# A change to a kernel

A Trainium2 kernel in raw Bass. Each change is traced through the code before it is run; then its result is given, and at the end why.

## The inputs

From the reference program:

~~~python
kernel_name = 'mk_adj_preln_d4_adj_r2_6d8cc0'
~~~

The reference program's inputs, by name, type and shape:

~~~text
x: float32 [64, 128, 64]
adj: float32 [64, 128, 128]
L1_gnn_W1: float32 [128, 192]
L1_gnn_b1: float32 [192]
L1_gnn_W2: float32 [192, 64]
L1_gnn_b2: float32 [64]
L2_gnn_gamma: float32 [64]
L2_gnn_beta: float32 [64]
L2_gnn_W: float32 [64, 64]
L2_gnn_b: float32 [64]
L3_gnn_W: float32 [64, 64]
L3_gnn_a: float32 [128, 1]
~~~

## The kernel

This version passes the check below. Parts that the changes do not touch are left out, as marked.

~~~python
from contextlib import ExitStack
import concourse.bass as bass
from concourse import mybir
F32 = mybir.dt.float32
BF16 = mybir.dt.bfloat16
ALU = mybir.AluOpType
ACT = mybir.ActivationFunctionType
AX_X = mybir.AxisListType.X
B, N, D, H = 64, 128, 64, 192
GB = 4
NG = B // GB
U = 4
ROUNDS = NG // U
HALF = H // 2
HB = 4
# ... lines 16 to 20 left out
BN_EPS = 1e-5
# ... lines 22 to 24 left out
def layers(nc, x_d, adj_d, w1_d, b1_d, w2_d, b2_d, gamma_d, beta_d, w3_d, b3_d, w4_d, a_d, out_d):
    with ExitStack() as ctx:
        def sb(name, shape, dt=F32):
            return ctx.enter_context(nc.sbuf_tensor(name, shape, dt))
        def sem(name):
            return ctx.enter_context(nc.semaphore(name))
        bank = [ctx.enter_context(nc.psum_tensor(f"bank{i}", [128, 512], F32)) for i in range(8)]
        ident = sb("ident", [N, N])
        negbig_ident = sb("negbig_ident", [N, N], BF16)
        ones_bf = sb("ones_bf", [N, N], BF16)
        ones_f = sb("ones_f", [N, N])
        w1a = sb("w1a", [D, H])
        w1b = sb("w1b", [D, H])
        w_t = sb("w_t", [D + 1, 2, 2, HALF])
# ... lines 39 to 53 stand in the diff
        h2_all = h_t_tile[:].rearrange("p b n -> p (b n)")[:, 0:B * D].rearrange("p (b f) -> p b f", f=D)
        edge_t_all = sb("edge_t_all", [N, B, N], BF16)
        no_edge_t_all = sb("no_edge_t_all", [N, B, N], BF16)
        def each(name, shape, dt=F32):
            return [sb(f"{name}{u}", shape, dt) for u in range(U)]
        abuf = each("abuf", [N, GB, N])
        a_t = each("a_t", [N, GB, N])
        xc = each("xc", [N, GB, D])
        sq = each("sq", [N, GB, D])
        hn = each("hn", [N, GB, D + 1])
        tmp = each("tmp", [N, GB, D])
        stat = each("stat", [N, 13, GB])
# ... lines 66 to 74 left out
        g = [sb(f"g{i}", [N, HB, N], BF16) for i in range(8)]
        count_p = sb("count_p", [N, HALF])
        sum_q = sb("sum_q", [N, HALF])
# ... lines 78 to 101 stand in the diff
        s_x = sem("x_loaded")
        s_a = [sem(f"adj_loaded{u}") for u in range(U)]
        s_const = sem("constants_made")
        s_ident = sem("identity_made")
        s_pool = sem("pool_steps")
        s_wprep = sem("weights_prepared")
        s_dve = sem("vector_steps")
        s_ones = sem("ones_made")
        class Points:
            def __init__(self, prefix, **orders):
                self.at, self.order = {}, {}
                for engine, names in orders.items():
                    sems = [sem(f"{prefix}_{engine}{u}") for u in range(U)]
                    for name in names:
                        self.at[name], self.order[name] = sems, names
            def sem(self, name, u):
                return self.at[name][u]
            def before(self, name, t):
                return t * len(self.order[name]) + self.order[name].index(name) + 1
            def now(self, name, t):
                return (t + 1) * len(self.order[name]) + self.order[name].index(name) + 1
            def start(self, eng, name):
                for s in self.at[name]:
                    eng.sem_inc(s, len(self.order[name]))
        A = Points("p0", vector=("xc1", "v1", "h0_ready", "edges_ready", "a_used", "degree_ready", "xc2", "v2", "h1_ready"),
# ... lines 127 to 154 left out
        s_x2 = sem("x2_ready")
        s_edge0 = sem("edge_phase_prepared")
        s_edge = sem("edge_vector_steps")
# ... lines 158 to 166 stand in the diff
        L_steps = [sem(f"p2_vector_steps{u}") for u in range(U)]
        s_sum = sem("norm_differences")
# ... lines 169 to 174 left out
        s_a2 = [sem(f"adj_loaded_again{u}") for u in range(U)]
        block = ctx.enter_context(nc.Block())
        def own_steps(eng, s, start, per_round=0, rnd=0):
            done = [0]
            def step(ins):
                done[0] += 1
                ins.then_inc(s, 1)
                eng.wait_ge(s, start + per_round * rnd + done[0])
# ... lines 183 to 189 left out
        def in_turn(*programs):
            programs = list(programs)
# ... lines 192 to 199 stand in the diff
                yield
                eng.wait_ge(s, t * per_round + done[0])
            step.done = done
# ... lines 203 to 211 stand in the diff
            for c in range(4):
                nb = B // 4
                sp.dma_start(x_all[:, 1 + c * nb:1 + (c + 1) * nb, :], x_v[:, c * nb:(c + 1) * nb, :]).then_inc(s_x, 16)
                if c == 0:
                    for u in range(U):
                        sp.dma_start(abuf[u][:], adj_v[u]).then_inc(s_a[u], 16)
            with sp.Fori(0, ROUNDS - 1) as t:
                for u in range(U):
                    sp.wait_ge(A.sem("a_used", u), A.now("a_used", t))
                    sp.dma_start(abuf[u][:], adj_v[bass.ds((t + 1) * U + u, 1)].rearrange("o i b k -> (o i) b k")).then_inc(s_a[u], 16)
            def feed(m, half):
                sp.wait_ge(s_zfree_lq, m + 1)
                sp.wait_ge(s_p23, m + 1)
# ... lines 225 to 228 left out
                sp.wait_ge(s_zfree, m + 1)
                n = NOH - 1
                for c in range(3):
                    sp.dma_start(rhs[half][3 * OH + c:3 * OH + c + 1, :, :], parts[half][:, c, 0, :]).then_inc(s_fed[half], 16)
                    sp.dma_start(lq[half][OH * c:OH * (c + 1), n, :],
                                 parts[half][OH * n:OH * (n + 1), c, 1, :]).then_inc(s_fed[half], 16)
            sp.wait_ge(s_const, 1)
# ... lines 236 to 240 left out
            for u in range(U):
                sp.wait_ge(A.sem("a_used", u), A.before("a_used", ROUNDS))
                sp.dma_start(abuf[u][:], adj_v[u]).then_inc(s_a2[u], 16)
            def store(gi, u, t):
                sp.wait_ge(L.sem("out_ready", u), L.now("out_ready", t))
                sp.dma_start(out_v[bass.ds(gi, 1)].rearrange("o j b f -> (o j) b f"), outb[u]).then_inc(s_out[u], 16)
                sp.wait_ge(s_out[u], t * 16 + 16)
# ... lines 248 to 257 stand in the diff
                store(NG - U + u, u, ROUNDS - 1)
            for u in range(U):
                sp.wait_ge(s_out[u], 16 * ROUNDS)
        @block.gpsimd
        def _(pool):
# ... lines 263 to 279 left out
            gp.memset(ones_f[:], 1.0).then_inc(s_const, 1)
            def later_parts_t(m, half):
                pool.wait_ge(s_rest_t, m + 1)
                gp.tensor_tensor(wait_carrier[:], ones_f[:, 0:1], ones_f[:, 0:1], ALU.mult)
# ... lines 284 to 286 left out
            def later_parts_j(m, half):
                pool.wait_ge(s_rest_j, m + 1)
                gp.tensor_tensor(wait_carrier[:], ones_f[:, 0:1], ones_f[:, 0:1], ALU.mult)
# ... lines 290 to 301 left out
        def _(act):
            sc = nc.scalar
            small = [(w1a[:], w1_d[0:D, :]), (w1b[:], w1_d[D:2 * D, :]),
# ... lines 305 to 314 stand in the diff
                return tile.rearrange("p b k -> p (b k)")
            act.sem_inc(s_ga, 2)
            A.start(act, "at_copied")
            L.start(act, "at_copied")
            def first_phase(u, t):
                act.wait_ge(A.sem("edges_ready", u), A.before("edges_ready", t))
                act.wait_ge(A.sem("at_psum", u), A.now("at_psum", t))
                sc.copy(flat(a_t[u][:]), bank[2 * u][:]).then_inc(A.sem("at_copied", u), 1)
                yield
                for k in ("1", "2"):
                    act.wait_ge(A.sem("xc" + k, u), A.now("xc" + k, t))
                    sc.square(sq[u][:], xc[u][:]).then_inc(A.sem("sq" + k, u), 1)
                    yield
                    act.wait_ge(A.sem("v" + k, u), A.now("v" + k, t))
                    sc.sqrt(stat[u][:, 3, :], stat[u][:, 2, :]).then_inc(A.sem("root" + k, u), 1)
                    yield
                    if k == "1":
                        act.wait_ge(A.sem("degree_ready", u), A.now("degree_ready", t))
                        sc.sqrt(stat[u][:, 9, :], stat[u][:, 8, :]).then_inc(A.sem("degree_root", u), 1)
                        yield
                act.wait_ge(A.sem("h1t_psum", u), A.now("h1t_psum", t))
                sc.copy(h_t_all[0:D, bass.ds((t * U + u) * GB, GB), :],
                        bank[2 * u][0:D, :].rearrange("p (b k) -> p b k", b=GB)).then_inc(A.sem("h1t_copied", u), 1)
# ... lines 338 to 340 left out
            def copy_h_t(m, gb):
                act.wait_ge(s_pqj, m)
                sc.copy(h_t[:], h_t_all[:, gb, :]).then_inc(s_ht, 1)
            def first_parts_t(m, half, loaded):
# ... lines 345 to 347 left out
                sc.copy(parts[half][:, 0].rearrange("p a b -> p (a b)"), bank[6][0:HALF, 0:2 * N]).then_inc(s_s1t, 1)
            def first_parts_j(m, half, combined):
# ... lines 350 to 352 left out
                sc.copy(f4[half][:, :, 1], bank[7][:, HALF:2 * HALF]).then_inc(s_s1j, 1)
                if combined is not None:
                    act.wait_ge(s_comb[half], combined)
                sc.copy(p_j[half][:], bank[7][:, 0:HALF]).then_inc(s_pj, 1)
            def copy_hm_t(done):
                act.wait_ge(s_hmt, done)
                sc.copy(hm_t[:].rearrange("p c j -> p (c j)"), bank[6][0:HALF, 2 * N:4 * N]).then_inc(s_hmc, 1)
            act.wait_ge(s_p0, 2)
            for u in range(U):
                act.wait_ge(A.sem("h1t_copied", u), A.before("h1t_copied", ROUNDS))
            sc.copy(h_t[:], h_t_all[:, 0, :]).then_inc(s_ht, 1)
# ... lines 364 to 366 left out
            with act.Fori(0, B) as b:
                for n in range(2 * QB):
# ... lines 369 to 377 left out
                    if n % 2:
                        act.wait_ge(s_za, b * QB + n // 2 + 1)
                        sc.activation(g[n % 8][:].rearrange("p h j -> p (h j)"), bank[n % 4][:], ACT.Sign).then_inc(s_ga, 1)
            copy_hm_t(B + 1)
            for c in range(4):
                act.wait_ge(s_sum, c + 1)
                sc.square(scratch[1][:, c * 1024:(c + 1) * 1024], scratch[0][:, c * 1024:(c + 1) * 1024]).then_inc(s_sq, 1)
            act.wait_ge(s_var, 1)
            sc.sqrt(norm_stat[:, 3, :], norm_stat[:, 2, :]).then_inc(s_root, 1)
            for c in range(4):
                act.wait_ge(s_sum, 4 + c + 1)
# ... lines 389 to 400 stand in the diff
                yield
# ... lines 402 to 415 stand in the diff
                    last = sc.activation(pairs[u][:, i, :], bank[2 * u][:, N * i:N * (i + 1)], ACT.Identity,
                                         bias=stat[u][:, 12, i:i + 1])
                last.then_inc(L.sem("e_copied", u), 1)
                yield
                act.wait_ge(L.sem("max_ready", u), L.now("max_ready", t))
                for i in range(GB):
                    last = sc.activation(pairs[u][:, i, :], no_edge[u][:, i, :], ACT.Exp, bias=stat[u][:, 9, i:i + 1],
                                         accum_out=stat[u][:, 10, i:i + 1])
                last.then_inc(L.sem("exp_done", u), 1)
                yield
                act.wait_ge(L.sem("pt_psum", u), L.now("pt_psum", t))
                sc.copy(flat(probs_t[u]), bank[2 * u + 1][:]).then_inc(L.sem("pt_copied", u), 1)
                yield
# ... lines 429 to 436 stand in the diff
            A.start(pe, "at_psum")
            L.start(pe, "at_psum")
            def first_phase(u, t):
                pe.wait_ge(A.sem("h1t_copied", u), A.before("h1t_copied", t))
# ... lines 441 to 443 left out
                last.then_inc(A.sem("at_psum", u), 1)
                yield
                pe.wait_ge(A.sem("edges_ready", u), A.now("edges_ready", t))
                pe.wait_ge(A.sem("at_copied", u), A.now("at_copied", t))
# ... lines 448 to 454 left out
                last.then_inc(A.sem("l0_psum", u), 1)
                yield
                pe.wait_ge(A.sem("h1_ready", u), A.now("h1_ready", t))
# ... lines 458 to 460 left out
                last.then_inc(A.sem("h1t_psum", u), 1)
                yield
            pe.wait_ge(s_ident, 1)
            pe.wait_ge(s_ones, 1)
# ... lines 465 to 477 stand in the diff
                    pe.wait_ge(s_rest_t, m)
                for k in range(2):
                    last = te.matmul(bank[6][0:HALF, N * k:N * (k + 1)], w_t[:, half, k, :], h_t_all[:, gb, :],
# ... lines 481 to 486 left out
            def edge_out_t(done, rests):
                pe.wait_ge(s_comb[1], done)
# ... lines 489 to 492 left out
            def edge_out(done, rests):
                pe.wait_ge(s_hmc, done)
# ... lines 495 to 558 left out
            for n in range(2 * QB - LAG, 2 * QB):
                masked_sum(n, B - 1)
# ... lines 561 to 574 stand in the diff
                    last = te.transpose(bank[2 * u][:, N * i:N * (i + 1)], abuf[u][:, i, :], ident[:])
                last.then_inc(L.sem("at_psum", u), 1)
                yield
# ... lines 578 to 591 stand in the diff
                pe.wait_ge(L.sem("y_ready", u), L.now("y_ready", t))
                for i in range(GB):
# ... lines 594 to 612 stand in the diff
                    last = te.transpose(bank[2 * u + 1][:, N * i:N * (i + 1)], pairs[u][:, i, :], ident[:])
                last.then_inc(L.sem("pt_psum", u), 1)
                yield
                pe.wait_ge(L.sem("pt_copied", u), L.now("pt_copied", t))
                for i in range(GB):
# ... lines 618 to 625 stand in the diff
            def bc(col, n=D, m=GB):
                return col.rearrange("p (b o) -> p b o", o=1).broadcast_to([N, m, n])
            def inverse_root(step, v, root, r, t, u, out):
                yield from step(ve.reciprocal(r, root))
                yield from step(ve.tensor_tensor(t, r, r, ALU.mult))
# ... lines 631 to 637 stand in the diff
                yield from step(ve.tensor_scalar(st[:, 1, :], st[:, 0, :], 1.0 / D, None, ALU.mult))
                ve.tensor_tensor(xc[u][:], x, bc(st[:, 1, :]), ALU.subtract).then_inc(points.sem("xc" + k, u), 1)
                yield
                dve.wait_ge(points.sem("sq" + k, u), points.now("sq" + k, t))
                yield from step(ve.tensor_reduce(st[:, 0, :], sq[u][:], AX_X, ALU.add))
                ve.tensor_scalar(st[:, 2, :], st[:, 0, :], 1.0 / D, LN_EPS, ALU.mult, ALU.add).then_inc(points.sem("v" + k, u), 1)
                yield
# ... lines 645 to 651 stand in the diff
                    pass
            def waiting(step):
                def run(ins):
                    step(ins)
# ... lines 656 to 669 stand in the diff
            ve.tensor_tensor(w_j[0:D, :, 0, :], wa, wb, ALU.add)
            step(ve.tensor_scalar(w_j[0:D, :, 1, :], wb, -1.0, None, ALU.mult))
            for c in range(2):
                by_block, before = (w_j[:, i].rearrange("p k (a o h) -> p k a o h", o=2, h=HB) for i in (c, 0))
# ... lines 674 to 703 left out
            ve.memset(x_all[:, 0, :], 0.0).then_inc(s_p0, 1)
            def first_phase(u, t):
                step = piecewise(dve, A_steps[u], V_P0, t)
# ... lines 707 to 713 stand in the diff
                ve.tensor_scalar(no_edge_t_all[:, bass.ds((t * U + u) * GB, GB), :], a_t[u][:], 0.0, None, ALU.is_le)\
                    .then_inc(A.sem("edges_ready", u), 1)
                yield
                dve.wait_ge(A.sem("at_psum", u), A.now("at_psum", t))
                ve.memset(st[:, 11, :], 0.0).then_inc(A.sem("a_used", u), 1)
                dve.wait_ge(A.sem("l0_psum", u), A.now("l0_psum", t))
                sums = bank[2 * u + 1][:, 0:GB * (D + 1)].rearrange("p (b f) -> p b f", b=GB)
                ve.tensor_copy(st[:, 8, :], sums[:, :, D]).then_inc(A.sem("degree_ready", u), 1)
                yield
                yield from step(ve.tensor_scalar(st[:, 10, :], sums[:, :, D], 1.0, None, ALU.max))
                yield from step(ve.reciprocal(st[:, 6, :], st[:, 10, :]))
# ... lines 725 to 731 stand in the diff
                yield from inverse_root(step, st[:, 8, :], st[:, 9, :], st[:, 4, :], st[:, 5, :], st[:, 6, :],
                                        degree_roots[:, 0, bass.ds((t * U + u) * GB, GB)])
                ve.tensor_tensor(degree_roots[:, 1, bass.ds((t * U + u) * GB, GB)],
                                 degree_roots[:, 0, bass.ds((t * U + u) * GB, GB)], st[:, 8, :], ALU.mult)
                ve.tensor_tensor(x, x, tmp[u][:], ALU.add).then_inc(A_steps[u], 1)
                step.done[0] += 1
                dve.wait_ge(A_steps[u], t * V_P0 + step.done[0])
# ... lines 739 to 742 left out
            dve.wait_ge(A.sem("h1t_copied", 2), A.before("h1t_copied", ROUNDS))
            for i in (4, 5):
# ... lines 745 to 755 stand in the diff
                    dve.wait_ge(s_p23, m)
                ve.tensor_tensor(rest_t[:].rearrange("p a b -> p (a b)"), bank[6][0:HALF, 0:2 * N],
# ... lines 758 to 764 left out
            def combine(step, half, done):
                r = bank[4 + half][:, 0:4 * HALF].rearrange("p (h c) -> p h c", c=4)
                dve.wait_ge(s_r[half], done)
                if half == 0:
                    dve.wait_ge(s_hmt, done)
                ve.tensor_tensor(count_p[:], r[:, :, 0], p_j[half][:], ALU.mult)
                step(ve.tensor_reduce(sum_q[:], r[:, :, 1:4], AX_X, ALU.add))
                ve.tensor_tensor(hm[:, half, :], count_p[:], sum_q[:], ALU.add).then_inc(s_comb[half], 1)
            def add_edge_out(slot, done):
                dve.wait_ge(s_y, done)
                x = x_all[:, slot, :]
                ve.tensor_tensor(x, x, bank[7][:, 2 * HALF:2 * HALF + D], ALU.add).then_inc(s_x2, 1)
# ... lines 777 to 779 left out
            with dve.Fori(0, B) as b:
                step = own_steps(dve, s_edge, 0, 2, b)
                for n in range(2 * QB):
# ... lines 783 to 791 left out
                    if not n % 2:
                        dve.wait_ge(s_zd, b * QB + n // 2 + 1)
                        ve.scalar_tensor_tensor(out=g[n % 8][:], in0=bank[n % 4][:].rearrange("p (h j) -> p h j", h=HB),
                                                scalar=0.0, in1=edge_t_all[:, bass.ds(b, 1), :].broadcast_to([N, HB, N]),
                                                op0=ALU.is_gt, op1=ALU.mult).then_inc(s_gd, 1)
# ... lines 797 to 799 left out
            dve.wait_ge(s_x2, B + 1)
            for i in range(2):
                dve.wait_ge(s_fed[i], 16 * 12 * (B + 1))
# ... lines 803 to 819 left out
            ve.tensor_scalar(ns[:, 2, :], ns[:, 0, :], 1.0 / D, LN_EPS, ALU.mult, ALU.add).then_inc(s_var, 1)
            dve.wait_ge(s_var, 1)
            dve.wait_ge(s_root, 1)
            whole(inverse_root(run, ns[:, 2, :], ns[:, 3, :], ns[:, 4, :], ns[:, 5, :], ns[:, 6, :], ns[:, 7, :]))
            for c, qs in enumerate(quarters):
# ... lines 825 to 833 stand in the diff
                ve.tensor_tensor(chunk(0, c), h2_all[:, qs, :],
                                 bn_mean_bc[:].rearrange("p (o f) -> p o f", o=1).broadcast_to([N, B // 4, D]),
                                 ALU.subtract).then_inc(s_sum, 1)
            for c in range(4):
# ... lines 838 to 866 stand in the diff
                dve.wait_ge(L.sem("x_psum", u), L.now("x_psum", t))
                yield from step(ve.tensor_tensor(xl[u], bank[2 * u][:, 0:GB * D].rearrange("p (b f) -> p b f", b=GB),
                                                 cb3[:].rearrange("p (o f) -> p o f", o=1).broadcast_to([N, GB, D]), ALU.add))
                ve.tensor_tensor(yl[u], xl[u], bc(degree_roots[:, 0, bass.ds((t * U + u) * GB, GB)]), ALU.mult)\
                    .then_inc(L.sem("y_ready", u), 1)
                yield
                dve.wait_ge(L.sem("ay_psum", u), L.now("ay_psum", t))
                yield from step(ve.tensor_tensor(tmp[u][:], bank[2 * u + 1][:, 0:GB * D].rearrange("p (b f) -> p b f", b=GB),
                                                 bc(degree_roots[:, 1, bass.ds((t * U + u) * GB, GB)]), ALU.mult))
                yield from step(ve.tensor_tensor(xc[u][:], xl[u], tmp[u][:], ALU.subtract))
# ... lines 877 to 890 stand in the diff
                yield from step(ve.tensor_tensor(xl[u], bank[2 * u][:, 0:GB * D].rearrange("p (b f) -> p b f", b=GB),
                                                 bc(st[:, 8, :]), ALU.mult))
                ve.tensor_scalar(tmp[u][:], xl[u], 0.0, None, ALU.min).then_inc(L.sem("att_scaled", u), 1)
                yield from step(ve.scalar_tensor_tensor(out=xc[u][:], in0=xl[u], scalar=0.0, in1=x, op0=ALU.max, op1=ALU.add))
                dve.wait_ge(L.sem("elu_exp", u), L.now("elu_exp", t))
                dve.wait_ge(s_out_free[u], t + 1)
# ... lines 897 to 904 stand in the diff
    import numpy as np
    import concourse.bacc as bacc
# ... lines 907 to 909 left out
    for name in _INS:
        a = np.ascontiguousarray(inputs[name])
        arrays[f"in_{name}"] = a
        args.append(nc.dram_tensor(f"in_{name}", a.shape, mybir.dt.from_np(a.dtype), kind="ExternalInput").ap())
# ... lines 914 to 917 left out
~~~

## The check

Each version is built for the chip and then run in the instruction-level simulator with its race detector on. The run must end, and the outputs must be finite and agree with the reference within bounds. A version can fail by a data race, a semaphore race, a deadlock, NaN or inf, wrong values, a read of memory that it has not written, or a refusal by the build. The simulator fills memory that was never written with NaN and refuses most reads of bytes that still belong to an earlier tile.

## Change 1, to the kernel above

~~~diff
--- before.py
+++ after.py
@@ -39,15 +39,15 @@
         w_j = sb("w_j", [D + 1, 2, 2, HALF])
         w2 = sb("w2", [HALF, 2, D])
         b2_bc = sb("b2_bc", [N, D])
-        gamma_c = sb("gamma_c", [D, 1])
-        beta_c = sb("beta_c", [D, 1])
-        w3 = sb("w3", [D, D])
+        gamma_c = sb("gamma_c", [2 * D, 1])
+        beta_c = sb("beta_c", [2 * D, 1])
+        w3 = sb("w3", [2 * D, D])
         b3_bc = sb("b3_bc", [N, D])
-        w4a = sb("w4a", [D, D + 1])
-        w4 = w4a[:, 0:D]
-        w4_t = sb("w4_t", [D, D])
+        w4 = sb("w4", [2 * D, D])
+        w4_pair = sb("w4_pair", [2 * D, 2, D + 1])
+        w4_t = sb("w4_t", [D, 2, D])
         a_c = sb("a_c", [D, 2])
-        wa2_bc = sb("wa2_bc", [D, N])
+        wa2_pair = sb("wa2_pair", [2 * D, 2, N])
         x_all = sb("x_all", [N, B + 1, D])
         h_t_tile = sb("h_t_tile", [N, B + 1, N])
         h_t_all = h_t_tile[0:D + 1]
@@ -78,24 +78,25 @@
         hm = sb("hm", [N, 2, HALF])
         hm_t = sb("hm_t", [HALF, 2, N])
         wait_carrier = sb("wait_carrier", [N, 1])
-        bn_part = sb("bn_part", [N, D])
+        bn_part = sb("bn_part", [N, 2, D])
         bn_parts = sb("bn_parts", [N, 4, D])
         ones_col = sb("ones_col", [N, 1], BF16)
         bn_mean_bc = sb("bn_mean_bc", [N, D])
-        bn_mean_c = sb("bn_mean_c", [D, 1])
-        bn_v = sb("bn_v", [D, 8])
-        ws3 = sb("ws3", [D, D])
+        bn_mean_c = sb("bn_mean_c", [2 * D, 1])
+        bn_v = sb("bn_v", [2 * D, 8])
+        ws3_pair = sb("ws3_pair", [2 * D, 2, D])
         shift_bc = sb("shift_bc", [D, N])
         cb3 = sb("cb3", [N, D])
         norm_stat = sb("norm_stat", [N, 8, B])
         scratch = [rhs[i][:].rearrange("p h j -> p (h j)").bitcast(F32) for i in range(2)]
-        def late(start, width, rows=N):
+        def late(start, width, graphs=GB):
             tiles = []
             for u in range(U):
                 first = (u // 2) * (GB * (4 * N + 4 * D)) + start
-                tiles.append(scratch[u % 2][0:rows, first:first + GB * width].rearrange("p (b k) -> p b k", b=GB))
+                tiles.append(scratch[u % 2][:, first:first + graphs * width].rearrange("p (b k) -> p b k", b=graphs))
             return tiles
-        no_edge, pairs, logits, h2_t = late(0, N), late(GB * N, N), late(GB * N * 2, N), late(GB * N * 3, N, D)
+        no_edge, pairs, logits, h2_t = late(0, N), late(GB * N, N), late(GB * N * 2, N), late(GB * N * 3, N, GB // 2)
+        h2_h3 = late(GB * N * 3 + GB // 2 * N, D)
         probs_t, h3_t = logits, h2_t
         xl, yl, wh, outb = (late(GB * (N * 4 + D * i), D) for i in range(4))
         s_w = sem("weights_loaded")
@@ -158,9 +159,9 @@
         s_bn = sem("bn_vector")
         s_bnp = sem("bn_psum")
         s_bna = sem("bn_scalar")
-        L = Points("p2", vector=("h2_ready", "a_used", "y_ready", "xc", "v", "h3_ready", "max_ready",
+        L = Points("p2", vector=("a_used", "y_ready", "xc", "v", "h3_ready", "max_ready",
                                  "att_scaled", "out_ready"),
-                   scalar=("at_copied", "dt_copied", "sq", "root", "h3t_copied", "term1_copied", "wh_copied", "e_copied", "exp_done", "pt_copied",
+                   scalar=("h2_ready", "at_copied", "dt_copied", "sq", "root", "h3t_copied", "term1_copied", "wh_copied", "e_copied", "exp_done", "pt_copied",
                            "elu_exp"),
                    tensor=("at_psum", "dt_psum", "x_psum", "ay_psum", "h3t_psum", "wh_psum", "e_psum", "pt_psum",
                            "att_psum"))
@@ -192,8 +193,8 @@
             while programs:
                 programs = [p for p in programs if next(p, self_done) is not self_done]
         self_done = object()
-        def piecewise(eng, s, per_round, t):
-            done = [0]
+        def piecewise(eng, s, per_round, t, first=0):
+            done = [first]
             def step(ins):
                 done[0] += 1
                 ins.then_inc(s, 1)
@@ -203,9 +204,11 @@
             return step
         adj_v = adj_d.rearrange("(g b) i k -> g i b k", b=GB)
         out_v = out_d.rearrange("(g b) j f -> g j b f", b=GB)
+        W_LOADS = 16
         V_LN = 8
         V_P0 = 2 * V_LN + 11
-        V_P2 = V_LN + 11
+        V_L2 = V_LN + 6
+        V_P2 = V_L2 + 5
         @block.sync
         def _(sp):
             x_v = x_d.rearrange("b j f -> j b f")
@@ -248,10 +251,13 @@
                 sp.sem_inc(s_out_free[u], 1)
             for u in range(U):
                 sp.sem_inc(s_out_free[u], 1)
+            def load_again(u, t):
+                sp.wait_ge(L.sem("a_used", u), L.now("a_used", t))
+                sp.dma_start(abuf[u][:], adj_v[bass.ds((t + 1) * U + u, 1)].rearrange("o i b k -> (o i) b k")).then_inc(s_a2[u], 16)
             with sp.Fori(0, ROUNDS - 1) as t:
-                for u in range(U):
-                    sp.wait_ge(L.sem("a_used", u), L.now("a_used", t))
-                    sp.dma_start(abuf[u][:], adj_v[bass.ds((t + 1) * U + u, 1)].rearrange("o i b k -> (o i) b k")).then_inc(s_a2[u], 16)
+                for first in (0, 2):
+                    for u in (first, first + 1):
+                        load_again(u, t)
                 for u in range(U):
                     store(t * U + u, u, t)
             for u in range(U):
@@ -305,10 +311,12 @@
                      (w_j[D:D + 1, :, 0, :], b1_d.rearrange("(o c h) -> o c h", o=1, c=2)),
                      (w2[:], w2_d.rearrange("(c h) o -> h c o", c=2)),
                      (b2_bc[:], b2_d.rearrange("(o f) -> o f", o=1).broadcast_to([N, D])),
-                     (gamma_c[:], gamma_d.rearrange("(f o) -> f o", o=1)),
-                     (beta_c[:], beta_d.rearrange("(f o) -> f o", o=1)),
-                     (w3[:], w3_d), (b3_bc[:], b3_d.rearrange("(o f) -> o f", o=1).broadcast_to([N, D])),
-                     (w4, w4_d), (a_c[:, 0:1], a_d[0:D, :]), (a_c[:, 1:2], a_d[D:2 * D, :])]
+                     (b3_bc[:], b3_d.rearrange("(o f) -> o f", o=1).broadcast_to([N, D])),
+                     (a_c[:, 0:1], a_d[0:D, :]), (a_c[:, 1:2], a_d[D:2 * D, :])]
+            for half in (slice(0, D), slice(D, 2 * D)):
+                small += [(gamma_c[half], gamma_d.rearrange("(f o) -> f o", o=1)),
+                          (beta_c[half], beta_d.rearrange("(f o) -> f o", o=1)), (w3[half], w3_d), (w4[half], w4_d)]
+            assert len(small) == W_LOADS
             for dst, src in small:
                 act.dma_start(dst, src).then_inc(s_w, 16)
             def flat(tile):
@@ -389,12 +397,17 @@
                 sc.square(scratch[1][:, c * 1024:(c + 1) * 1024], scratch[0][:, c * 1024:(c + 1) * 1024]).then_inc(s_sq, 1)
             act.wait_ge(s_bn, 4)
             sc.activation(bn_v[:, 1:2], bn_v[:, 0:1], ACT.Sqrt).then_inc(s_bna, 1)
-            def last_phase(u, t):
+            def second_layer(u, t):
+                act.wait_ge(L.sem("h3t_psum", u), L.before("h3t_psum", t))
+                sc.copy(h2_h3[u], h2_all[:, bass.ds((t * U + u) * GB, GB), :]).then_inc(L.sem("h2_ready", u), 1)
+                yield
                 act.wait_ge(L.sem("at_psum", u), L.now("at_psum", t))
                 sc.copy(flat(a_t[u][:]), bank[2 * u][:]).then_inc(L.sem("at_copied", u), 1)
                 yield
                 act.wait_ge(L.sem("dt_psum", u), L.now("dt_psum", t))
-                sc.copy(flat(h2_t[u]), bank[2 * u + 1][0:D, :]).then_inc(L.sem("dt_copied", u), 1)
+                sc.copy(flat(h2_t[u]), bank[2 * u + 1][:, 0:2 * N]).then_inc(L.sem("dt_copied", u), 1)
+                yield
+                yield
                 yield
                 act.wait_ge(L.sem("xc", u), L.now("xc", t))
                 sc.square(sq[u][:], xc[u][:]).then_inc(L.sem("sq", u), 1)
@@ -402,14 +415,14 @@
                 act.wait_ge(L.sem("v", u), L.now("v", t))
                 sc.sqrt(stat[u][:, 3, :], stat[u][:, 2, :]).then_inc(L.sem("root", u), 1)
                 yield
+            def attention(u, t):
                 act.wait_ge(L.sem("h3t_psum", u), L.now("h3t_psum", t))
-                sc.copy(flat(h3_t[u]), bank[2 * u][0:D, :]).then_inc(L.sem("h3t_copied", u), 1)
+                sc.copy(flat(h3_t[u]), bank[2 * u][:, 0:2 * N]).then_inc(L.sem("h3t_copied", u), 1)
                 yield
                 act.wait_ge(L.sem("wh_psum", u), L.now("wh_psum", t))
                 products = bank[2 * u + 1][:, 0:GB * (D + 1)].rearrange("p (b f) -> p b f", b=GB)
                 sc.copy(stat[u][:, 12, :], products[:, :, D]).then_inc(L.sem("term1_copied", u), 1)
                 sc.copy(wh[u], products[:, :, 0:D]).then_inc(L.sem("wh_copied", u), 1)
-                yield
                 act.wait_ge(L.sem("term1_copied", u), L.now("term1_copied", t))
                 act.wait_ge(L.sem("e_psum", u), L.now("e_psum", t))
                 for i in range(GB):
@@ -429,8 +442,12 @@
                 act.wait_ge(L.sem("att_scaled", u), L.now("att_scaled", t))
                 sc.activation(yl[u], tmp[u][:], ACT.Exp).then_inc(L.sem("elu_exp", u), 1)
                 yield
-            with act.Fori(0, ROUNDS) as t:
-                in_turn(*(last_phase(u, t) for u in range(U)))
+            in_turn(second_layer(0, 0), second_layer(1, 0))
+            in_turn(second_layer(2, 0), second_layer(3, 0), attention(0, 0), attention(1, 0))
+            with act.Fori(1, ROUNDS) as t:
+                in_turn(second_layer(0, t), second_layer(1, t), attention(2, t - 1), attention(3, t - 1))
+                in_turn(second_layer(2, t), second_layer(3, t), attention(0, t), attention(1, t))
+            in_turn(attention(2, ROUNDS - 1), attention(3, ROUNDS - 1))
         @block.tensor
         def _(pe):
             te = nc.tensor
@@ -465,13 +482,13 @@
             with pe.Fori(0, ROUNDS) as t:
                 in_turn(*(first_phase(u, t) for u in range(U)))
             pe.wait_ge(s_const, 1)
-            pe.wait_ge(s_w, 16 * 12)
+            pe.wait_ge(s_w, 16 * W_LOADS)
             for u in range(U):
                 pe.wait_ge(A.sem("h1t_copied", u), A.before("h1t_copied", ROUNDS))
             pe.wait_ge(s_p0, 1)
-            te.transpose(bank[0][0:D, 0:D], w4, ident[0:D, 0:D]).then_inc(s_bnp, 1)
+            te.transpose(bank[0][0:D, 0:D], w4[0:D, :], ident[0:D, 0:D]).then_inc(s_bnp, 1)
             pe.wait_ge(s_wprep, 1)
-            te.matmul(bank[0][0:D, 64:66], w4_t[:], a_c[:], start=True, stop=True).then_inc(s_bnp, 1)
+            te.matmul(bank[0][:, 64:66], w4_t[:].rearrange("p o f -> p (o f)"), a_c[:], start=True, stop=True).then_inc(s_bnp, 1)
             pe.wait_ge(s_wprep, 2)
             def project_t(m, half, gb):
                 if m is not None:
@@ -561,14 +578,15 @@
             edge_out_t(B + 1, 2 * B + 2)
             edge_out(B + 1, 2 * B + 1)
             pe.wait_ge(s_bn, 1)
-            te.matmul(bank[0][:, 0:D], ones_f[:], bn_part[:], start=True, stop=True)
-            te.matmul(bank[0][0:D, 64:65], bn_part[:], ones_f[:, 0:1], start=True, stop=True).then_inc(s_bnp, 1)
+            sums = bn_part[:].rearrange("p o f -> p (o f)")
+            te.matmul(bank[0][:, 0:D], ones_f[:], bn_part[:, 0, :], start=True, stop=True)
+            te.matmul(bank[0][:, 64:65], sums, ones_f[:, 0:1], start=True, stop=True).then_inc(s_bnp, 1)
             pe.wait_ge(s_bn, 3)
-            te.matmul(bank[0][0:D, 64:65], bn_part[:], ones_f[:, 0:1], start=True, stop=True).then_inc(s_bnp, 1)
+            te.matmul(bank[0][:, 64:65], sums, ones_f[:, 0:1], start=True, stop=True).then_inc(s_bnp, 1)
             pe.wait_ge(s_bn, 5)
-            te.matmul(bank[1][:, 0:D], shift_bc[:], w3[:], start=True, stop=True).then_inc(s_bnp, 1)
+            te.matmul(bank[1][:, 0:D], shift_bc[:], w3[0:D, :], start=True, stop=True).then_inc(s_bnp, 1)
             pe.wait_ge(s_bn, 6)
-            def last_phase(u, t):
+            def second_layer(u, t):
                 pe.wait_ge(L.sem("att_scaled", u), L.before("att_scaled", t))
                 pe.wait_ge(s_a2[u], t * 16 + 16)
                 for i in range(GB):
@@ -578,14 +596,15 @@
                 pe.wait_ge(L.sem("pt_copied", u), L.before("pt_copied", t))
                 pe.wait_ge(L.sem("h2_ready", u), L.now("h2_ready", t))
                 te.matmul(bank[2 * u + 1][:, 511:512], ident[:], ones_f[:, 0:1], start=True, stop=True)
-                for i in range(GB):
-                    last = te.transpose(bank[2 * u + 1][0:D, N * i:N * (i + 1)], hn[u][:, i, 0:D], ident[:])
+                for i in range(GB // 2):
+                    last = te.transpose(bank[2 * u + 1][:, N * i:N * (i + 1)], h2_h3[u][:, 2 * i:2 * i + 2, :].rearrange("p o f -> p (o f)"), ident[:])
                 last.then_inc(L.sem("dt_psum", u), 1)
                 yield
                 pe.wait_ge(L.sem("at_copied", u), L.now("at_copied", t))
                 pe.wait_ge(L.sem("dt_copied", u), L.now("dt_copied", t))
-                for i in range(GB):
-                    last = te.matmul(bank[2 * u][:, D * i:D * (i + 1)], h2_t[u][:, i, :], ws3[:], start=True, stop=True)
+                for i in range(GB // 2):
+                    last = te.matmul(bank[2 * u][:, 2 * D * i:2 * D * (i + 1)], h2_t[u][:, i, :],
+                                     ws3_pair[:].rearrange("p o f -> p (o f)"), start=True, stop=True)
                 last.then_inc(L.sem("x_psum", u), 1)
                 yield
                 pe.wait_ge(L.sem("at_copied", u), L.now("at_copied", t))
@@ -594,19 +613,22 @@
                     last = te.matmul(bank[2 * u + 1][:, D * i:D * (i + 1)], a_t[u][:, i, :], yl[u][:, i, :], start=True, stop=True)
                 last.then_inc(L.sem("ay_psum", u), 1)
                 yield
+            def attention(u, t):
                 pe.wait_ge(L.sem("h3_ready", u), L.now("h3_ready", t))
                 te.matmul(bank[2 * u][:, 511:512], ident[:], ones_f[:, 0:1], start=True, stop=True)
-                for i in range(GB):
-                    last = te.transpose(bank[2 * u][0:D, N * i:N * (i + 1)], hn[u][:, i, 0:D], ident[:])
+                for i in range(GB // 2):
+                    last = te.transpose(bank[2 * u][:, N * i:N * (i + 1)], h2_h3[u][:, 2 * i:2 * i + 2, :].rearrange("p o f -> p (o f)"), ident[:])
                 last.then_inc(L.sem("h3t_psum", u), 1)
                 yield
                 pe.wait_ge(L.sem("h3t_copied", u), L.now("h3t_copied", t))
-                for i in range(GB):
-                    last = te.matmul(bank[2 * u + 1][:, (D + 1) * i:(D + 1) * (i + 1)], h3_t[u][:, i, :], w4a[:],
-                                     start=True, stop=True)
+                for i in range(GB // 2):
+                    last = te.matmul(bank[2 * u + 1][:, 2 * (D + 1) * i:2 * (D + 1) * (i + 1)], h3_t[u][:, i, :],
+                                     w4_pair[:].rearrange("p o f -> p (o f)"), start=True, stop=True)
                 last.then_inc(L.sem("wh_psum", u), 1)
-                te.matmul(bank[2 * u][:], wa2_bc[:], h3_t[u].rearrange("p b k -> p (b k)"),
-                          start=True, stop=True).then_inc(L.sem("e_psum", u), 1)
+                for k in range(2):
+                    last = te.matmul(bank[2 * u][:].rearrange("p (i o k) -> p i o k", o=2, k=N)[:, :, k, :], wa2_pair[:, k, :],
+                                     h3_t[u], start=True, stop=True)
+                last.then_inc(L.sem("e_psum", u), 1)
                 yield
                 pe.wait_ge(L.sem("exp_done", u), L.now("exp_done", t))
                 for i in range(GB):
@@ -618,8 +640,12 @@
                     last = te.matmul(bank[2 * u][:, D * i:D * (i + 1)], probs_t[u][:, i, :], wh[u][:, i, :], start=True, stop=True)
                 last.then_inc(L.sem("att_psum", u), 1)
                 yield
-            with pe.Fori(0, ROUNDS) as t:
-                in_turn(*(last_phase(u, t) for u in range(U)))
+            in_turn(second_layer(0, 0), second_layer(1, 0))
+            in_turn(second_layer(2, 0), second_layer(3, 0), attention(0, 0), attention(1, 0))
+            with pe.Fori(1, ROUNDS) as t:
+                in_turn(second_layer(0, t), second_layer(1, t), attention(2, t - 1), attention(3, t - 1))
+                in_turn(second_layer(2, t), second_layer(3, t), attention(0, t), attention(1, t))
+            in_turn(attention(2, ROUNDS - 1), attention(3, ROUNDS - 1))
         @block.vector
         def _(dve):
             ve = nc.vector
@@ -631,7 +657,7 @@
                 yield from step(ve.tensor_tensor(u, t, v, ALU.mult))
                 yield from step(ve.tensor_scalar(t, u, -0.5, 1.5, ALU.mult, ALU.add))
                 yield from step(ve.tensor_tensor(out, r, t, ALU.mult))
-            def norm_relu(step, x, u, t, points, k, done):
+            def norm_relu(step, x, out, u, t, points, k, done):
                 st = stat[u]
                 ve.memset(st[:, 11, :], 0.0)
                 yield from step(ve.tensor_reduce(st[:, 0, :], x, AX_X, ALU.add))
@@ -645,7 +671,7 @@
                 dve.wait_ge(points.sem("v" + k, u), points.now("v" + k, t))
                 dve.wait_ge(points.sem("root" + k, u), points.now("root" + k, t))
                 yield from inverse_root(step, st[:, 2, :], st[:, 3, :], st[:, 4, :], st[:, 5, :], st[:, 6, :], st[:, 7, :])
-                ve.scalar_tensor_tensor(out=hn[u][:, :, 0:D], in0=xc[u][:], scalar=0.0, in1=bc(st[:, 7, :]),
+                ve.scalar_tensor_tensor(out=out, in0=xc[u][:], scalar=0.0, in1=bc(st[:, 7, :]),
                                         op0=ALU.max, op1=ALU.mult).then_inc(points.sem(done, u), 1)
             def whole(program):
                 for _ in program:
@@ -656,14 +682,14 @@
                     return iter(())
                 return run
             A.start(dve, "xc1")
-            L.start(dve, "xc")
+            L.start(dve, "a_used")
             dve.sem_inc(s_comb[0], 1)
             dve.sem_inc(s_gd, 2)
             for u in range(U):
                 ve.memset(hn[u][:, :, D:D + 1], 1.0)
             ve.memset(ones_col[:], 1.0).then_inc(s_ones, 1)
             step = own_steps(dve, s_dve, 0)
-            dve.wait_ge(s_w, 16 * 12)
+            dve.wait_ge(s_w, 16 * W_LOADS)
             wa = w1a[:].rearrange("p (c h) -> p c h", c=2)
             wb = w1b[:].rearrange("p (c h) -> p c h", c=2)
             ve.memset(w_j[D:D + 1, :, 1, :], 0.0)
@@ -707,7 +733,7 @@
                 st = stat[u]
                 x = x_all[:, bass.ds((t * U + u) * GB + 1, GB), :]
                 dve.wait_ge(A.sem("h1t_psum", u), A.before("h1t_psum", t))
-                yield from norm_relu(step, x, u, t, A, "1", "h0_ready")
+                yield from norm_relu(step, x, hn[u][:, :, 0:D], u, t, A, "1", "h0_ready")
                 yield
                 dve.wait_ge(A.sem("at_copied", u), A.now("at_copied", t))
                 ve.tensor_scalar(edge_t_all[:, bass.ds((t * U + u) * GB, GB), :], a_t[u][:], 0.0, None, ALU.is_gt)
@@ -725,7 +751,7 @@
                 yield from step(ve.tensor_tensor(tmp[u][:], sums[:, :, 0:D], bc(st[:, 6, :]), ALU.mult))
                 yield from step(ve.tensor_tensor(x, x, tmp[u][:], ALU.add))
                 yield from step(ve.tensor_copy(st[:, 10, :], bank[2 * u + 1][:, GB * (D + 1):GB * (D + 2)]))
-                yield from norm_relu(step, x, u, t, A, "2", "h1_ready")
+                yield from norm_relu(step, x, hn[u][:, :, 0:D], u, t, A, "2", "h1_ready")
                 ve.tensor_tensor(tmp[u][:], b2_bc[:].rearrange("p (o f) -> p o f", o=1).broadcast_to([N, GB, D]),
                                  bc(st[:, 10, :]), ALU.mult)
                 dve.wait_ge(A.sem("degree_root", u), A.now("degree_root", t))
@@ -745,11 +771,19 @@
                 step(ve.memset(bank[i][:], 0.0))
             ve.memset(stat[0][:, 11, :], 0.0).then_inc(s_p0, 1)
             dve.wait_ge(s_bnp, 1)
-            ve.tensor_copy(w4_t[:], bank[0][0:D, 0:D]).then_inc(s_wprep, 1)
+            ve.memset(w4_pair[:], 0.0)
+            ve.memset(wa2_pair[:], 0.0)
+            ve.memset(ws3_pair[:], 0.0)
+            for k in range(2):
+                last = ve.tensor_copy(w4_t[:, k, :], bank[0][0:D, 0:D])
+            last.then_inc(s_wprep, 1)
             dve.wait_ge(s_bnp, 2)
-            step(ve.tensor_copy(bn_v[:, 0:2], bank[0][0:D, 64:66]))
-            ve.tensor_copy(w4a[:, D:D + 1], bn_v[:, 0:1])
-            ve.tensor_copy(wa2_bc[:], bn_v[:, 1:2].broadcast_to([D, N])).then_inc(s_wprep, 1)
+            step(ve.tensor_copy(bn_v[:, 0:2], bank[0][:, 64:66]))
+            for k, half in enumerate((slice(0, D), slice(D, 2 * D))):
+                ve.tensor_copy(w4_pair[half, k, 0:D], w4[half])
+                ve.tensor_copy(w4_pair[half, k, D:D + 1], bn_v[half, 0:1])
+                last = ve.tensor_copy(wa2_pair[half, k, :], bn_v[half, 1:2].broadcast_to([D, N]))
+            last.then_inc(s_wprep, 1)
             def rests_t(m, half):
                 dve.wait_ge(s_s1t, m + 1)
                 if not isinstance(m, int) or m:
@@ -825,9 +859,10 @@
                 last = ve.scalar_tensor_tensor(out=h2_all[:, qs, :], in0=chunk(0, c), scalar=0.0,
                                                in1=bc(ns[:, 7, qs], D, B // 4), op0=ALU.max, op1=ALU.mult)
             step(last)
-            ve.tensor_reduce(bn_part[:], h2_all[:].rearrange("p b f -> p f b"), AX_X, ALU.add).then_inc(s_bn, 1)
+            step(ve.tensor_reduce(bn_part[:, 0, :], h2_all[:].rearrange("p b f -> p f b"), AX_X, ALU.add))
+            ve.tensor_copy(bn_part[:, 1, :], bn_part[:, 0, :]).then_inc(s_bn, 1)
             dve.wait_ge(s_bnp, 3)
-            ve.tensor_scalar(bn_mean_c[:], bank[0][0:D, 64:65], 1.0 / (B * N), None, ALU.mult)
+            ve.tensor_scalar(bn_mean_c[:], bank[0][:, 64:65], 1.0 / (B * N), None, ALU.mult)
             ve.tensor_scalar(bn_mean_bc[:], bank[0][:, 0:D], 1.0 / (B * N), None, ALU.mult).then_inc(s_bn, 1)
             dve.wait_ge(s_bn, 2)
             for c, qs in enumerate(quarters):
@@ -838,29 +873,30 @@
                 dve.wait_ge(s_sq, 4 + c + 1)
                 last = ve.tensor_reduce(bn_parts[:, c, :], chunk(1, c).rearrange("p b f -> p f b"), AX_X, ALU.add)
             step(last)
-            ve.tensor_reduce(bn_part[:], bn_parts[:].rearrange("p c f -> p f c"), AX_X, ALU.add).then_inc(s_bn, 1)
+            step(ve.tensor_reduce(bn_part[:, 0, :], bn_parts[:].rearrange("p c f -> p f c"), AX_X, ALU.add))
+            ve.tensor_copy(bn_part[:, 1, :], bn_part[:, 0, :]).then_inc(s_bn, 1)
             dve.wait_ge(s_bnp, 4)
-            ve.tensor_scalar(bn_v[:, 0:1], bank[0][0:D, 64:65], 1.0 / (B * N), BN_EPS, ALU.mult, ALU.add).then_inc(s_bn, 1)
+            ve.tensor_scalar(bn_v[:, 0:1], bank[0][:, 64:65], 1.0 / (B * N), BN_EPS, ALU.mult, ALU.add).then_inc(s_bn, 1)
             dve.wait_ge(s_bna, 1)
             dve.wait_ge(s_bn, 4)
             whole(inverse_root(run, bn_v[:, 0:1], bn_v[:, 1:2], bn_v[:, 2:3], bn_v[:, 3:4], bn_v[:, 4:5], bn_v[:, 5:6]))
             step(ve.tensor_tensor(bn_v[:, 6:7], bn_v[:, 5:6], gamma_c[:], ALU.mult))
             step(ve.tensor_tensor(bn_v[:, 7:8], bn_mean_c[:], bn_v[:, 6:7], ALU.mult))
             step(ve.tensor_tensor(bn_v[:, 0:1], beta_c[:], bn_v[:, 7:8], ALU.subtract))
-            ve.tensor_scalar(ws3[:], w3[:], bn_v[:, 6:7], None, ALU.mult)
-            ve.tensor_copy(shift_bc[:], bn_v[:, 0:1].broadcast_to([D, N])).then_inc(s_bn, 1)
+            for k, half in enumerate((slice(0, D), slice(D, 2 * D))):
+                ve.tensor_scalar(ws3_pair[half, k, :], w3[half], bn_v[half, 6:7], None, ALU.mult)
+            ve.tensor_copy(shift_bc[:], bn_v[0:D, 0:1].broadcast_to([D, N])).then_inc(s_bn, 1)
             dve.wait_ge(s_bnp, 5)
             ve.tensor_tensor(cb3[:], bank[1][:, 0:D], b3_bc[:], ALU.add).then_inc(s_bn, 1)
             dve.wait_ge(s_bn, 6)
-            def last_phase(u, t):
+            def second_layer(u, t):
                 step = piecewise(dve, L_steps[u], V_P2, t)
                 st = stat[u]
                 x = x_all[:, bass.ds((t * U + u) * GB + 1, GB), :]
-                dve.wait_ge(L.sem("h3t_psum", u), L.before("h3t_psum", t))
-                ve.tensor_copy(hn[u][:, :, 0:D], h2_all[:, bass.ds((t * U + u) * GB, GB), :])
-                ve.memset(st[:, 11, :], 0.0).then_inc(L.sem("h2_ready", u), 1)
                 dve.wait_ge(s_a2[u], t * 16 + 16)
                 yield from step(ve.tensor_scalar(no_edge[u], abuf[u][:], 0.0, NEG_INF, ALU.is_le, ALU.mult))
+                yield
+                yield
                 dve.wait_ge(L.sem("at_psum", u), L.now("at_psum", t))
                 ve.memset(st[:, 11, :], 0.0).then_inc(L.sem("a_used", u), 1)
                 yield
@@ -877,14 +913,20 @@
                 yield from step(ve.scalar_tensor_tensor(out=tmp[u][:], in0=xc[u][:], scalar=LEAK2, in1=xc[u][:],
                                                         op0=ALU.mult, op1=ALU.max))
                 yield from step(ve.tensor_tensor(x, x, tmp[u][:], ALU.add))
-                yield from norm_relu(step, x, u, t, L, "", "h3_ready")
-                yield
+                yield from norm_relu(step, x, h2_h3[u], u, t, L, "", "h3_ready")
+                assert step.done[0] == V_L2, step.done
+                yield
+            def attention(u, t):
+                step = piecewise(dve, L_steps[u], V_P2, t, V_L2)
+                st = stat[u]
+                x = x_all[:, bass.ds((t * U + u) * GB + 1, GB), :]
                 dve.wait_ge(L.sem("e_copied", u), L.now("e_copied", t))
                 yield from step(ve.scalar_tensor_tensor(out=logits[u], in0=pairs[u], scalar=LEAK3, in1=pairs[u],
                                                         op0=ALU.mult, op1=ALU.max))
                 yield from step(ve.tensor_tensor(no_edge[u], logits[u], no_edge[u], ALU.add))
                 ve.tensor_reduce(st[:, 9, :], no_edge[u], AX_X, ALU.max, negate=True).then_inc(L.sem("max_ready", u), 1)
-                yield
+                for _ in range(4):
+                    yield
                 dve.wait_ge(L.sem("exp_done", u), L.now("exp_done", t))
                 yield from step(ve.reciprocal(st[:, 8, :], st[:, 10, :]))
                 dve.wait_ge(L.sem("att_psum", u), L.now("att_psum", t))
@@ -897,8 +939,12 @@
                 ve.scalar_tensor_tensor(out=outb[u], in0=yl[u], scalar=-1.0, in1=xc[u][:], op0=ALU.add,
                                         op1=ALU.add).then_inc(L.sem("out_ready", u), 1)
                 assert step.done[0] == V_P2, step.done
-            with dve.Fori(0, ROUNDS) as t:
-                in_turn(*(last_phase(u, t) for u in range(U)))
+            in_turn(second_layer(0, 0), second_layer(1, 0))
+            in_turn(second_layer(2, 0), second_layer(3, 0), attention(0, 0), attention(1, 0))
+            with dve.Fori(1, ROUNDS) as t:
+                in_turn(second_layer(0, t), second_layer(1, t), attention(2, t - 1), attention(3, t - 1))
+                in_turn(second_layer(2, t), second_layer(3, t), attention(0, t), attention(1, t))
+            in_turn(attention(2, ROUNDS - 1), attention(3, ROUNDS - 1))
 _INS = ['x', 'adj', 'L1_gnn_W1', 'L1_gnn_b1', 'L1_gnn_W2', 'L1_gnn_b2', 'L2_gnn_gamma', 'L2_gnn_beta',
         'L2_gnn_W', 'L2_gnn_b', 'L3_gnn_W', 'L3_gnn_a']
 def kernel(**inputs):
~~~

### Trace

1. Hunks in order:
- 39: gamma_c, beta_c, w3 and w4 get 128 rows. New w4_pair, w4_t [D,2,D], wa2_pair.
- 78: bn_part [N,2,D], 128-row bn_mean_c and bn_v, ws3_pair. `late` takes `graphs`; h2_t has 2 slabs, new h2_h3.
- 158: h2_ready moves from the vector points to the scalar points.
- 192/203: piecewise `first`; W_LOADS, V_L2.
- 248: SP load_again.
- 305: 16 weight loads.
- 389-429: ACT split into second_layer and attention, with a skewed schedule.
- 465-618: PE likewise, with pair matmuls.
- 631-897: DVE likewise, norm_relu `out`, pair weights, bn on 128 rows.

2. Load count. Unpaired entries: w1a, w1b, w_j, w2, b2_bc, b3_bc and two of a_c, so 8. The loop adds 4 per half, so 16. `assert len(small) == W_LOADS` holds, and both printed waits use 16*16. Waits in omitted lines cannot be judged.

3. Scratch layout, in floats within a u slot of GB*(4*128+4*64)=3072. h2_t starts at 1536 and is 2*128=256 wide. h2_h3 starts at 1536+256=1792 and is 4*64=256 wide, ending at 2048, where xl begins. No overlap. u=2,3 end at 6144.

4. Space: growth is w4 +516, w4_t +256, wa2 +512, ws3 +256, bn_part +256 bytes, about 1.8 KB. The total cannot be formed, because rhs, lq and others are in omitted lines.

5. Pair weights. Are the zero blocks written before the copies? `ve.memset(w4_pair[:], 0.0)` and its two neighbours precede the w4_t copies, whose last increments s_wprep. PE waits for that before its second s_bnp increment, and DVE waits `s_bnp, 2` before `w4_pair[half, k, 0:D]`. So the memsets are ordered before the overlapping writes. ws3_pair is filled much later. PE reads of w4_pair and wa2_pair come after `s_wprep, 2`; those of ws3_pair after s_bn 5 and 6.
The matmul `bank[0][:, 64:66]` with w4_t flattened to [64,128] gives W4·a on rows 0..63 and again on 64..127. All 128 rows of bn_v[:,0:2] are therefore written, and bn_v[half] starts in the same quadrant as its destination.

6. Pair shapes. Transposing h2_h3[:, 2i:2i+2] as [128,128] puts graph 2i on partitions 0..63 and 2i+1 on 64..127. x: block-diagonal ws3_pair gives columns 128i+64o = D*(2i+o), as DVE reads them. wh: 130i+65o = 65*(2i+o), as `products` reads. e: `[:, :, k, :]` selects columns 256i+128k = N*(2i+k); wa2_pair[:,k,:] is non-zero only on half k. Output [128,2,128] matches moving h3_t [128,2,128] in one bank. The second start clears bits, not data (the Trainium skill, PSUM), and neither matmul accumulates. All correct.

7. Batch norm. `step(reduce)` waits before the copy to bn_part[:,1,:], and s_bn 1 and 3 sit on the copy. PE reads after them; the rewrite of bn_part comes after s_bnp 3. The mean and variance columns get 128 rows. shift_bc uses rows 0..63 with w3[0:D]. s_bn still runs 1..6.

8. Semaphore values. Vector has 8 points, scalar 12, tensor 9. ACT increments h2_ready, at_copied, dt_copied, sq, root, then h3t_copied, term1, wh, e_copied, exp_done, pt_copied, elu_exp: list order. DVE: a_used, y_ready, xc, v, h3_ready, max_ready, att_scaled, out_ready: list order; starting by "a_used" adds 8. Round 0 `before("h3t_psum")` waits 5 with 9 present. Round 1 waits 14, which is round 0's increment.
Each u alternates second_layer and attention: u=0 within one iteration, u=2 with attention(2,t-1) before second_layer(2,t). At t=1 attention(2,0), at t=3 attention(2,2), the tail does attention(2,3).

9. DVE step counts. second_layer: no_edge, xl, tmp, xc, tmp, x = 6, and norm_relu 3+5 = 8, so 14 = V_L2. attention: logits, no_edge, reciprocal, xl, xc = 5, so 19 = V_P2. Both asserts hold, and L_steps waits run t*19+1..19.

10. Does ACT's new write to h2_h3 race? Round 0: ACT has waited `s_bn, 4`. That follows DVE's reductions of scratch, DVE's s_fed waits, and PE's s_bnp 4 after all edge matmuls. h2_all is written before s_bn 1. Later rounds: the wait on h3t_psum of round t-1 means PE has read h3, and PE had waited h3_ready, so DVE's write is done. DVE's h3 write in round t follows its waits on x_psum and ay_psum, hence after the dt transposes. Ordered on both sides.

11. h2_t/h3_t: dt_copied overwrites h3_t of t-1, whose last reader is the e matmul; ACT waited e_psum in attention t-1. h3t_copied overwrites h2_t after h3t_psum, later on PE than x_psum.

12. Banks: at_psum into 2u waits att_scaled of t-1; dt into 2u+1 waits pt_copied; x waits at_copied; ay waits behind dt_copied; h3t waits h3_ready, after DVE read x and ay. wh follows h3t_copied; e in bank 2u likewise. pt waits exp_done, after the wh copies; att waits pt_copied, after e_copied. Every reuse has its wait.

13. Deadlock from the new interleaving? Take the group S2,S3,T0,T1. PE segments: at, h3t, dt, wh+e, x, pt, ay, att. ACT: h2, h3t copy, at copy, e copy, dt copy, exp, pt copy, elu, then sq, root. DVE S: no_edge at trip 0, at_psum at 3, x_psum at 4, y_ready at 5, ay_psum at 6, xc at 12, sq at 13, root at 15, h3_ready at 20. DVE T: e_copied at 0, max_ready at 2, exp_done at 6, att_psum at 7, att_scaled at 8, elu_exp at 9.
Run: h2_ready, at, h3t, dt, wh/e all go without DVE, so e_copied arrives. DVE reaches max_ready at trip 2, before x_psum. ACT does exp after dt_copied; PE x, then pt. DVE y_ready at trip 5 frees ay, then att follows pt_copied; DVE 6,7,8 pass, elu_exp frees 9. ACT's sq wants xc at 12, and DVE blocks on sq only at 13, both tiles having issued xc. No cycle.

14. SP. Iteration t loads round t+1 for u=0..3 before stores of t. out_ready(2,t) comes in DVE's next iteration beside second_layer(0,t+1), whose s_a2 load is already issued. s_out_free for (0,t) needs store(0,t-1), whose predecessors are all earlier out_ready and a_used. abuf reuse waits a_used, after at_psum and after the no_edge step. It progresses.

15. Removed waits. The yield between wh_copied and term1's wait only regroups. The removed DVE copy to hn took an h3t_psum wait, now on ACT. no_edge rewrites at t: DVE waited exp_done of t-1, so ACT's read is finished. Stat columns stay per u.

16. No fault found. The riskiest new access is ACT's copy into h2_h3 in aliased scratch, closed by `act.wait_ge(s_bn, 4)` in round 0 and `L.before("h3t_psum", t)` after. The forecast is a pass, with residual risk in omitted waits and space.

Verdict before the run: it passes the check (chance of passing: 90 in 100).

### Result

The version passed the check.

## Why change 1 passed

A near version deadlocked:

~~~text
DeadlockException: Deadlock detected!
simulate(): machine quiescent with 28 timeline(s) still parked — deadlock:
  core 0 I-1999: parked on SemWait { wait: SyncWait { sync_type: semaphore, id: 164, ant_name: Some("p2_vector2"), wait_mode: sem_ge_reg, wait_value: None, wait_reg: Some("PE_tmp_1996") }, receive_overhead_ns: 29 }
  core 0 I-3250: parked on SemWait { wait: SyncWait { sync_type: semaphore, id: 166, ant_name: Some("p2_scalar0"), wait_mode: sem_ge_imm, wait_value: Some(24), wait_reg: None }, receive_overhead_ns: 11 }
[cut]
~~~

From that version to this one:

~~~diff
--- before.py
+++ after.py
@@ -408,4 +408,6 @@
                 sc.copy(flat(h2_t[u]), bank[2 * u + 1][:, 0:2 * N]).then_inc(L.sem("dt_copied", u), 1)
                 yield
+                yield
+                yield
                 act.wait_ge(L.sem("xc", u), L.now("xc", t))
                 sc.square(sq[u][:], xc[u][:]).then_inc(L.sem("sq", u), 1)
@@ -442,8 +444,8 @@
                 yield
             in_turn(second_layer(0, 0), second_layer(1, 0))
-            in_turn(attention(0, 0), attention(1, 0), second_layer(2, 0), second_layer(3, 0))
+            in_turn(second_layer(2, 0), second_layer(3, 0), attention(0, 0), attention(1, 0))
             with act.Fori(1, ROUNDS) as t:
-                in_turn(attention(2, t - 1), attention(3, t - 1), second_layer(0, t), second_layer(1, t))
-                in_turn(attention(0, t), attention(1, t), second_layer(2, t), second_layer(3, t))
+                in_turn(second_layer(0, t), second_layer(1, t), attention(2, t - 1), attention(3, t - 1))
+                in_turn(second_layer(2, t), second_layer(3, t), attention(0, t), attention(1, t))
             in_turn(attention(2, ROUNDS - 1), attention(3, ROUNDS - 1))
         @block.tensor
@@ -640,8 +642,8 @@
                 yield
             in_turn(second_layer(0, 0), second_layer(1, 0))
-            in_turn(attention(0, 0), attention(1, 0), second_layer(2, 0), second_layer(3, 0))
+            in_turn(second_layer(2, 0), second_layer(3, 0), attention(0, 0), attention(1, 0))
             with pe.Fori(1, ROUNDS) as t:
-                in_turn(attention(2, t - 1), attention(3, t - 1), second_layer(0, t), second_layer(1, t))
-                in_turn(attention(0, t), attention(1, t), second_layer(2, t), second_layer(3, t))
+                in_turn(second_layer(0, t), second_layer(1, t), attention(2, t - 1), attention(3, t - 1))
+                in_turn(second_layer(2, t), second_layer(3, t), attention(0, t), attention(1, t))
             in_turn(attention(2, ROUNDS - 1), attention(3, ROUNDS - 1))
         @block.vector
@@ -894,4 +896,6 @@
                 dve.wait_ge(s_a2[u], t * 16 + 16)
                 yield from step(ve.tensor_scalar(no_edge[u], abuf[u][:], 0.0, NEG_INF, ALU.is_le, ALU.mult))
+                yield
+                yield
                 dve.wait_ge(L.sem("at_psum", u), L.now("at_psum", t))
                 ve.memset(st[:, 11, :], 0.0).then_inc(L.sem("a_used", u), 1)
@@ -922,5 +926,6 @@
                 yield from step(ve.tensor_tensor(no_edge[u], logits[u], no_edge[u], ALU.add))
                 ve.tensor_reduce(st[:, 9, :], no_edge[u], AX_X, ALU.max, negate=True).then_inc(L.sem("max_ready", u), 1)
-                yield
+                for _ in range(4):
+                    yield
                 dve.wait_ge(L.sem("exp_done", u), L.now("exp_done", t))
                 yield from step(ve.reciprocal(st[:, 8, :], st[:, 10, :]))
@@ -936,8 +941,8 @@
                 assert step.done[0] == V_P2, step.done
             in_turn(second_layer(0, 0), second_layer(1, 0))
-            in_turn(attention(0, 0), attention(1, 0), second_layer(2, 0), second_layer(3, 0))
+            in_turn(second_layer(2, 0), second_layer(3, 0), attention(0, 0), attention(1, 0))
             with dve.Fori(1, ROUNDS) as t:
-                in_turn(attention(2, t - 1), attention(3, t - 1), second_layer(0, t), second_layer(1, t))
-                in_turn(attention(0, t), attention(1, t), second_layer(2, t), second_layer(3, t))
+                in_turn(second_layer(0, t), second_layer(1, t), attention(2, t - 1), attention(3, t - 1))
+                in_turn(second_layer(2, t), second_layer(3, t), attention(0, t), attention(1, t))
             in_turn(attention(2, ROUNDS - 1), attention(3, ROUNDS - 1))
 _INS = ['x', 'adj', 'L1_gnn_W1', 'L1_gnn_b1', 'L1_gnn_W2', 'L1_gnn_b2', 'L2_gnn_gamma', 'L2_gnn_beta',
~~~

The riskiest place is the shared trip order in a group such as `in_turn(second_layer(2, 0), second_layer(3, 0), attention(0, 0), attention(1, 0))`. One engine's blocked wait there holds up both phases.

On DVE, attention waits for `elu_exp` at trip 9, while second_layer issues `xc` only at trip 12. ACT must therefore issue `elu_exp` without first waiting for that `xc`. The two extra `yield`s after `dt_copied` move ACT's `xc` wait from trip 3 to trip 5, behind `elu_exp` at trip 4. DVE then gets its exponential, goes on to `xc`, and blocks on `sq` only at trip 13.

In the near version ACT waited for `xc` of tiles 2 and 3 at trip 3, before `elu_exp`. DVE waited for `elu_exp` at trip 6, before issuing `xc` at trip 10. That is a cycle. The message fits: `p2_scalar0` at immediate 24 is 12 + 11 + 1, which is `elu_exp` of tile 0 in round 0. The register wait on `p2_vector2` is likely PE at `h3_ready` of tile 2, downstream of the stuck DVE.

The rule comes from the code: each engine program meets its waits in emitted order, so no two engines may each wait for something the other emits later. The DVE yields and the order swap alone would leave `xc` ahead of `elu_exp` on ACT (not run).

On a chip. No chip run of this version is shown, and a pass in the simulator leaves that open.

The trace in hindsight. The forecast was right. Step 13 decided it: ACT order "pt copy, elu, then sq, root", DVE `elu_exp` at trip 9, `xc` at 12, `sq` at 13. All recount correctly, though the step never quotes the ACT yields that give this order, and it follows one group only; the group with `attention(2, t - 1)` has the same trip structure. The counts of 12 scalar points, 14 and 19 steps, and 1,796 bytes of growth also hold. The result settles the open doubts of steps 2 and 4 for this build: the waits in left-out lines and the space total. Step 10 rests partly on left-out edge-phase lines; the store lines behind step 14 are all printed.

To carry over. When two phases are interleaved by yields on several engines, tabulate the trip of each wait and increment per engine, and check that no engine waits for one phase's result ahead of the increment that the producer needs first for the other phase.
